# A change to a kernel

A Trainium2 kernel in raw Bass. Each change is traced through the code before it is run; then its result is given, and at the end why.

## The inputs

From the reference program:

~~~python
kernel_name = 'mk_gnn_resnorm_d2_gnn_r8_6b7390'
~~~

The reference program's inputs, by name, type and shape:

~~~text
x: float32 [1250, 512]
src: int32 [21250]
dst: int32 [21250]
edge_weight: float32 [21250]
node_vec1: float32 [1250, 1]
L0_gnn_f_w1: float32 [64, 16]
L0_gnn_f_b1: float32 [16]
L0_gnn_f_w2: float32 [16, 16]
L0_gnn_f_b2: float32 [16]
L0_gnn_s1_w: float32 [4, 16, 512]
L0_gnn_s1_b: float32 [4, 512]
L0_gnn_b1_w: float32 [4, 16, 512]
L0_gnn_b1_b: float32 [4, 512]
L0_gnn_wq: float32 [4, 512, 512]
L0_gnn_bq: float32 [4, 512]
L0_gnn_wk: float32 [4, 512, 512]
L0_gnn_bk: float32 [4, 512]
L0_gnn_wv: float32 [4, 512, 512]
L0_gnn_bv: float32 [4, 512]
L0_gnn_wo: float32 [4, 512, 512]
L0_gnn_bo: float32 [4, 512]
L0_gnn_s2_w: float32 [4, 16, 512]
L0_gnn_s2_b: float32 [4, 512]
L0_gnn_b2_w: float32 [4, 16, 512]
L0_gnn_b2_b: float32 [4, 512]
L0_gnn_m_w1: float32 [4, 512, 512]
L0_gnn_m_b1: float32 [4, 512]
L0_gnn_m_w2: float32 [4, 512, 512]
L0_gnn_m_b2: float32 [4, 512]
L1_gnn_weight: float32 [512, 512]
~~~

## The kernel

This version passes the check below. Parts that the changes do not touch are left out, as marked.

~~~python
# ... lines 1 to 4 stand in the diff
ALU = mybir.AluOpType
ACT = mybir.ActivationFunctionType
AX = mybir.AxisListType
F32 = mybir.dt.float32
F32R = mybir.dt.float32r
BF16 = mybir.dt.bfloat16
F16 = mybir.dt.float16
I32 = mybir.dt.int32
P = 128
N = 1250
NT = -(-N // P)
NP = NT * P
LAST = N - (NT - 1) * P
D = 512
KT = D // P
H = 4
DH = D // H
LAYERS = 4
# ... lines 23 to 25 left out
SCALE = float(DH) ** -0.5
ABSENT = -1e30
E = 21250
GK = 3
GE = GK * P
NG = -(-E // GE)
# ... lines 32 to 45 left out
AHEAD_PIECES = KT + 2
S1, S2, B1, B2, BV = range(5)
KINDS, CKINDS = 5, 4
BIAS_ROWS = 3 * LAYERS * KT
BIG = 3.0e38
COND_PART = (0, 0, 0, 1, 1, 2)
WEIGHT_PART = (0, 1, 2, 0, 1, 0)
START = NT
GAP = NT * N - 8 * NP
V_HEAD = NT * N - NT * 2 * D
ZERO_BY_DMA, ZERO_SOURCE = range(7), NT - 1
# ... lines 57 to 69 stand in the diff
ACT_GROUPS = tuple(j for j in range(8) if j != DVE_GROUP)
TWO_PI = 6.283185307179586
TURN = (6.28125, 2029.0 / 2 ** 20, TWO_PI - 6.28125 - 2029.0 / 2 ** 20)
# ... lines 73 to 83 left out
LBUFS = 4
assert H * NT % LBUFS == 0
QKO = KT
MLP1 = QKO + 3 * H
MLP2 = MLP1 + KT
JOBS_AT = {1: ("v0",), 2: ("v1",), 3: ("v2",), 4: ("qk0",), 5: ("qk1",), 6: ("v3",), 7: ("v4",), 8: ("qk2", "v5"),
           9: ("qk3", "v6", "qk4", "v7")}
# ... lines 91 to 94 left out
PER = dict(
# ... lines 96 to 99 left out
    scores_ready=H * NT, masked=H * NT, exped=H * NT, recip_ready=H * NT,
# ... lines 101 to 105 left out
    piece_hi=4 * H + 2 * KT, piece_split=4 * H + 2 * KT, pads_zero=3,
    bias_cur=1,
)
def build(nc, T, out):
    ctx = ExitStack()
    with ctx:
        def sb(name, shape, dt, c=ctx):
            return c.enter_context(nc.sbuf_tensor(name, shape, dt))
        def sem(name):
            return ctx.enter_context(nc.semaphore(name))
        w_dram = nc.dram_tensor("w_table", [NT, P, N], F32).ap()
        l_dram = nc.dram_tensor("l_table", [NT, P, N], F32).ap()
# ... lines 118 to 122 left out
        bias_all = sb("bias_all", [P, 3, LAYERS, KT], F32)
# ... lines 124 to 142 left out
        with ExitStack() as prep:
            row_raw = sb("row_raw", [KINDS + CKINDS * C16, LAYERS * D], F32, prep)
            row_part = [sb("row_part0", [KINDS + CKINDS * C16, LAYERS * D], BF16, prep)]
# ... lines 146 to 150 left out
        with ExitStack() as prep:
# ... lines 152 to 155 left out
            hcond = sb("hcond", [C16, NP], F32, prep)
        x = sb("x", [P, NT, D], F32)
        with ExitStack() as fin:
# ... lines 159 to 165 stand in the diff
            mw_lo = [sb("mw1_lo", [P, KT, D], F32R, mlp)]
        with ExitStack() as fin:
            res = sb("res", [P, 2, D], F32, fin)
            lw_hi = sb("lw_hi", [P, KT, D], F32R, fin)
            lw_lo = sb("lw_lo", [P, KT, D], F32R, fin)
        q_hi = sb("q_hi", [P, NP], F32R)
        q_lo = sb("q_lo", [P, NP], F32R)
        k_hi = sb("k_hi", [P, NP], F32R)
        k_lo = sb("k_lo", [P, NP], F32R)
# ... lines 175 to 180 left out
        rest_of_counts = sb("rest_of_counts", [P, GAP], F32)
        yT = sb("yT", [P, NT, 2, KT, P], F32R)
        with ExitStack() as prep:
            rest_of_weights = sb("rest_of_weights", [P, V_HEAD], F32, prep)
            with ExitStack() as load:
                iota_i = sb("iota_i", [P, NP], I32, load)
# ... lines 187 to 190 left out
            with ExitStack() as full:
                oh_src = sb("oh_src", [P, P], BF16, full)
                oh_dst = sb("oh_dst", [P, 4, N], BF16, full)
            onehot = sb("onehot", [P, SBUFS, GK, NP], BF16, prep)
# ... lines 195 to 216 left out
        with ExitStack() as prep:
            row_part += [sb(f"row_part{i}", [KINDS + CKINDS * C16, LAYERS * D], BF16, prep) for i in (1, 2)]
            bias_rows = sb("bias_rows", [BIAS_ROWS, P], F32, prep)
# ... lines 220 to 226 left out
        with ExitStack() as prep:
# ... lines 228 to 230 left out
            iota_h = sb("iota_h", [P, NP], F16, prep)
            dist = sb("dist", [P, 2, NP], F16, prep)
# ... lines 233 to 235 left out
        prob = sb("prob", [P, 3, NP], F32)
        ps = ctx.enter_context(nc.psum_tensor("ps", [P, 8 * 512], F32))
        def bank(b, lo=0, hi=512):
            return ps[:, b * 512 + lo:b * 512 + hi]
        S = {name: sem(name) for name in PER}
        piece_in = [sem(f"piece_in{i}") for i in range(2)]
        first_in = [sem(f"first_in{i}") for i in range(AHEAD_PIECES)]
        stacks1_in, stacks2_in, bo_in, b2_in = sem("stacks1_in"), sem("stacks2_in"), sem("bo_in"), sem("b2_in")
        noise_in, f_in, bias_in, x_in, src_in, weight_in, dst_in = (
            sem(n) for n in ("noise_in", "f_in", "bias_in", "x_in", "src_in", "weight_in", "dst_in"))
        pre_set, rows_in, rchain, row_parts, stack_out, stack_set, ones_set = (
            sem(n) for n in ("pre_set", "rows_in", "rchain", "row_parts", "stack_out", "stack_set", "ones_set"))
        pchain, dchain, f_set, sin_ready, emb_ready, hraw, hsilu = (
            sem(n) for n in ("pchain", "dchain", "f_set", "sin_ready", "emb_ready", "hraw", "hsilu"))
        cond_raw, cond_hi, cond_parts, cond_turned, cstack_set, iota_set, iota_cast = (
            sem(n) for n in ("cond_raw", "cond_hi", "cond_parts", "cond_turned", "cstack_set", "iota_set", "iota_cast"))
        zero_source, zero_dma, zero_pool, zero_act = (sem(n) for n in ("zero_source", "zero_dma", "zero_pool", "zero_act"))
        src_cast, off_made, dst_cast, edges_turned, bias_turned, bias_copied, eplan = (
            sem(n) for n in ("src_cast", "off_made", "dst_cast", "edges_turned", "bias_turned", "bias_copied", "eplan"))
# ... lines 255 to 265 stand in the diff
        fvar, x0_bn = sem("fvar"), sem("x0_bn")
        pool_passed, dve_passed, act_passed = sem("pool_passed"), sem("dve_passed"), sem("act_passed")
        z_ready, z_hi_done, z_split, pad_zero = (sem(n) for n in ("z_ready", "z_hi_done", "z_split", "pad_zero"))
        wt_in = [sem(f"wt_in{i}") for i in range(3)]
        wt_turned, wt_hi_done, wt_split, agg_ready, agg_added, res_ready = (sem(n) for n in ("wt_turned", "wt_hi_done", "wt_split", "agg_ready", "agg_added", "res_ready"))
        stored = [sem(f"stored{i}") for i in range(2)]
# ... lines 272 to 278 left out
        def wo_bank(h, t):
            return {NT - 4: 2, NT - 3: 3, NT - 2: 4}.get(t, 7) if h == H - 1 else 7
# ... lines 281 to 286 left out
        NCHUNKS = ((0, 512), (512, HALF), (HALF, HALF + 512), (HALF + 512, NP))
# ... lines 288 to 294 left out
        def pieces(h, g, r):
            if h == H - 1 and g == GROUPS - 1:
                return {0: [MLP1], 1: [MLP1 + 1], 3: [MLP1 + 2]}.get(r, [])
            if r == 1 and g == 0:
                return []
            if r == 3 and g == 0:
                return [QKO + 3 * h + 2]
# ... lines 302 to 307 stand in the diff
            raw = piece[:, n % 2, :]
            if n < QKO:
                return raw, wv_hi[:, n, :], wv_lo[:, n, :]
            if n >= MLP1:
                which, t = divmod(n - MLP1, KT)
                return raw, mw_hi[which][:, t, :], mw_lo[which][:, t, :]
            what = (n - QKO) % 3
            if what == 2:
                return raw, wo_hi[:], wo_lo[:]
            return raw.rearrange("p (t n) -> p t n", t=KT), wqk_hi[:, what], wqk_lo[:, what]
# ... lines 318 to 323 left out
        def _(sp):
# ... lines 325 to 328 left out
                sp.dma_start(dst[FULL_G:NG, 0:TAIL_E], src[rows:E].rearrange("(o e) -> o e", o=1)).then_inc(loaded, 16)
            sp.dma_start(dst_i[FULL_G:NG, TAIL_E:GE],
                         T["dst"][E - (GE - TAIL_E):E].rearrange("(o e) -> o e", o=1)).then_inc(dst_in, 16)
# ... lines 332 to 344 stand in the diff
            for s in S.values():
# ... lines 346 to 351 stand in the diff
            for k, name in enumerate(("s1_w", "s2_w", "b1_w", "b2_w")):
                rows = slice(KINDS + k * C16, KINDS + (k + 1) * C16)
                sp.dma_start(row_raw[rows, :].rearrange("j (l d) -> j l d", l=LAYERS),
# ... lines 355 to 359 left out
            for i, (lo, hi) in enumerate(((0, HALF), (HALF, N))):
# ... lines 361 to 381 left out
            def load_b2(l):
                sp.wait_ge(S["bo_added"], START + l * PER["bo_added"] + NT)
                sp.dma_start(bo_rows[:], T["L0_gnn_m_b2"][bass.ds(l, 1), :].broadcast_to([P, D])).then_inc(b2_in, 16)
            def piece_rows(l, n):
                if QKO <= n < MLP1:
                    h, what = divmod(n - QKO, 3)
# ... lines 388 to 391 left out
                name, t = ("L0_gnn_wv", n) if n < QKO else (("L0_gnn_m_w1", n - MLP1) if n < MLP2 else ("L0_gnn_m_w2", n - MLP2))
                return T[name][bass.ds(l, 1), t * P:(t + 1) * P, :].rearrange("o p n -> p (o n)")
            def load_piece(l, n):
                sp.wait_ge(S["piece_split"], START + l * PER["piece_split"] + n - 1)
                dst = piece[:, n % 2, :]
                if QKO <= n < MLP1 and (n - QKO) % 3 < 2:
                    dst = dst.rearrange("p (t n) -> p t n", t=KT)
                sp.dma_start(dst, piece_rows(l, n)).then_inc(piece_in[n % 2], 16)
            sp.wait_ge(zero_dma, 16 * (len(ZERO_BY_DMA) + 2))
# ... lines 401 to 403 left out
            for n in range(AHEAD_PIECES):
                sp.dma_start(first_raw(n), piece_rows(0, n)).then_inc(first_in[n], 16)
# ... lines 406 to 408 left out
            sp.dma_start(x[0:LAST, NT - 1, :], T["x"][(NT - 1) * P:N, :]).then_inc(x_in, 16)
            def store_weights(i):
                lo, hi = W_PARTS[i]
                sp.dma_start(w_dram[lo:hi].rearrange("t p n -> p t n"), CW[:, 1, lo:hi, :]).then_inc(w_stored[i], 16)
            sp.wait_ge(tables_done, 1)
# ... lines 414 to 449 stand in the diff
                        load_piece(l + 1, n)
                    sp.wait_ge(S["b2_added"], START + l * PER["b2_added"] + NT)
                    load_bo(l + 1)
            for l in range(LAYERS):
                layer(l, l < LAYERS - 1)
            sp.wait_ge(S["masked"], START + LAYERS * PER["masked"])
            for i in range(LBUFS):
                sp.wait_ge(l_in[i], 16 * (LAYERS * H * NT // LBUFS + 1))
            sp.dma_start(x0[:, 0:NT - 1, :], T["x"][0:(NT - 1) * P, :].rearrange("(t p) d -> p t d", p=P)).then_inc(x0_in, 16)
            sp.dma_start(x0[0:LAST, NT - 1, :], T["x"][(NT - 1) * P:N, :]).then_inc(x0_in, 16)
            sp.wait_ge(S["o_ready"], START + LAYERS * PER["o_ready"])
            sp.dma_start(lw_raw[:], T["L1_gnn_weight"].rearrange("(t p) d -> p t d", p=P)).then_inc(lw_in, 16)
            sp.wait_ge(pad_zero, 1)
            for j in range(NT):
                if j >= 3:
                    sp.wait_ge(wt_turned, 3 * (j - 2))
                sp.dma_start(prob[:, j % 3, 0:N], w_dram[j]).then_inc(wt_in[j % 3], 16)
# ... lines 467 to 473 left out
        def _(pool):
# ... lines 475 to 477 left out
            pool.iota(iota_i[:], [[1, NP]], base=0, channel_multiplier=0).then_inc(iota_set, 1)
# ... lines 479 to 481 left out
            for half_, t in ZERO_BY_POOL:
                pool.memset(CW[:, half_, t, :], 0.0).then_inc(zero_pool, 1)
# ... lines 484 to 493 left out
            pool.memset(sin_a[:, N - HALF:HALF], 0.0).then_inc(f_set, 1)
# ... lines 495 to 497 left out
            def link(m):
                link_n[0] += 1
                m.then_inc(pchain, 1)
                pool.wait_ge(pchain, link_n[0])
# ... lines 502 to 507 stand in the diff
                link(pool.tensor_tensor(c32[:, 1], c32[:, 0], cparts[:, :, 0, :], ALU.subtract))
                pool.tensor_copy(cparts[:, :, 3, :], c32[:, 1]).then_inc(cond_parts, 1)
                link(pool.tensor_copy(cparts[:, :, 4, :], c32[:, 1]))
                pool.wait_ge(cond_parts, 1)
                link(pool.tensor_tensor(c32[:, 1], c32[:, 1], cparts[:, :, 3, :], ALU.subtract))
# ... lines 513 to 518 left out
            def weigh(c, lo, hi):
                for part in range(3):
# ... lines 521 to 523 left out
                    m = pool.tensor_tensor(o, oh, wp.unsqueeze(3).to_broadcast([P, hi - lo, GK, WIN]), ALU.mult)
# ... lines 525 to 529 left out
            for c in range(NCH):
# ... lines 531 to 535 left out
                for work in between.get(c, ()):
                    work()
            pool.wait_ge(bias_copied, 1)
            def layer(l, ahead):
                def wait(name, n):
                    pool.wait_ge(S[name], START + l * PER[name] + n)
                def settled():
                    pool.sem_inc(pool_passed, 1)
# ... lines 544 to 547 left out
                    pool.tensor_scalar(rs[:, i:i + 1], mv[:, i, 1:2], EPS, None, ALU.add).then_inc(S["var_eps"], 1)
                    wait("var_eps", n + 1)
                    pool.tensor_tensor(rs[:, i:i + 1], rs[:, i:i + 1], half[:], ALU.pow).then_inc(S["rstd_ready"], 1)
# ... lines 551 to 556 stand in the diff
                    pool.tensor_tensor(x[:, t, :], x[:, t, :], bo_rows[:], ALU.add).then_inc(S["bo_added"], 1)
                def add_b2(t):
                    wait("centered", NT + t + 1)
                    pool.tensor_tensor(x[:, t, :], x[:, t, :], bo_rows[:], ALU.add).then_inc(S["b2_added"], 1)
                def h_rest(c, half_):
                    wait("h_relu", 2 * c + half_ + 1)
                    pool.tensor_tensor(hT_lo[:, c % 2, 2 * half_:2 * half_ + 2, :], h32[:, half_],
                                       hT_hi[:, c % 2, 2 * half_:2 * half_ + 2, :].bitcast(F32), ALU.subtract)\
# ... lines 565 to 568 left out
                pool.tensor_copy(bias[:], bias_all[:, :, bass.ds(l, 1), :].rearrange("p k o t -> p k (o t)")).then_inc(S["bias_cur"], 1)
                for t in range(NT - 1 if l else 0, NT):
                    rsqrt(t)
                    if l == 0 and t == EARLY_STATS - 1:
                        pool.wait_ge(tables_done, 1)
# ... lines 574 to 581 stand in the diff
                pool.wait_ge(bo_in, l * 16 + 16)
                for t in range(NT):
                    add_bo(t)
# ... lines 585 to 614 left out
            for l in range(LAYERS):
                layer(l, l < LAYERS - 1)
            pool.wait_ge(S["m2_ready"], START + LAYERS * NT)
            pool.memset(prob[:, :, N:NP], 0.0).then_inc(pad_zero, 1)
# ... lines 619 to 625 left out
        def _(act):
            act.wait_ge(iota_set, 1)
            for t in ZERO_BY_ACT:
                act.activation(CW[:, 0, t, :], nil[:].to_broadcast([P, N]), ACT.Copy).then_inc(zero_act, 1)
                if t == 0:
                    act.wait_ge(iota_set, 3)
                    act.activation(iota_h[:], iota_i[:], ACT.Copy).then_inc(iota_cast, 1)
                    act.wait_ge(src_in, 32)
                    act.activation(ef[:, 0, :], src_i[:], ACT.Copy).then_inc(src_cast, 1)
                    act.wait_ge(dst_in, 48)
                    act.activation(ef[:, 2, :], dst_i[:], ACT.Copy).then_inc(dst_cast, 1)
            act.wait_ge(iota_cast, 1)
            def distance(group, q):
                act.activation(dist[:, q % 2, :], iota_h[:], ACT.Abs, bias=eT[:, 0, GK - 1, group:group + 1], scale=-1.0)\
# ... lines 640 to 647 stand in the diff
                else:
                    act.wait_ge(rchain, i)
                act.activation(row_part[i][:], row_raw[:], ACT.Copy).then_inc(row_parts, 1)
# ... lines 651 to 657 stand in the diff
            def silu(i):
                lo, hi = NCHUNKS[i]
                act.wait_ge(hraw, i + 1)
                act.activation(hcond[:, lo:hi], ps[0:C16, (6 + i % 2) * 512:(6 + i % 2) * 512 + hi - lo], ACT.Silu, bias=f_b1[:, 0:1])\
                   .then_inc(hsilu, 1)
            def cond_copy():
                act.wait_ge(cond_raw, 1)
                raw = bank(7, 0, NT * C16).rearrange("p (t c) -> p t c", c=C16)
                act.activation(c32[:, 0], raw, ACT.Copy).then_inc(cond_hi, 1)
                act.activation(cparts[:, :, 0:3, :], raw.unsqueeze(2).to_broadcast([P, NT, 3, C16]), ACT.Copy).then_inc(cond_hi, 1)
            def cond_stack():
                act.wait_ge(cond_turned, 1)
                for b, lo, hi in ((6, 0, 8 * P), (7, 8 * P, NP)):
                    act.activation(cstack[0:SLOTS * C16, lo:hi], bank(b).bitcast(BF16)[0:SLOTS * C16, 0:hi - lo], ACT.Copy)\
                       .then_inc(cstack_set, 1)
            between = {6: (biases,), 8: (lambda: row_hi(0),), 13: (sines,), 17: (lambda: silu(0), lambda: silu(1)), 21: (lambda: row_hi(1),),
                       23: (lambda: silu(2), lambda: silu(3)), 28: (cond_copy,), 31: (lambda: row_hi(2),), 39: (cond_stack,),
                       **{44 + 2 * n: (lambda n=n: first_hi(n),) for n in range(AHEAD_PIECES)}}
            act.wait_ge(eplan, 2)
            flag = act.value_load(grow_i[0:1, NG:NG + 1], min_val=0, max_val=1)
            for n in range(NG):
                for work in between.get(n, ()):
# ... lines 680 to 682 left out
                with act.If(flag < 1):
# ... lines 684 to 686 left out
                    act.wait_ge(a_onehot, START + q)
                    if n + 1 < NG:
                        distance(n + 1 if (n + 1) % UNROLL_G != DVE_GROUP else n + 2, q + 1)
                    act.wait_ge(a_dist, START + q + 1)
                    act.wait_ge(e_sum, START + n - AHEAD)
                    act.activation(onehot[:, n % SBUFS, GK - 1, :], dist[:, q % 2, :], ACT.Relu, bias=1.0, scale=-1.0)\
                       .then_inc(a_onehot, 1)
            act.wait_ge(tables_done, 1)
# ... lines 695 to 697 left out
            def log_counts(n):
                t = L_ORDER[n]
                act.activation(CW[:, 0, t, :], CW[:, 0, t, :], ACT.Ln, bias=tiny[:], scale=2.0).then_inc(log_made, 1)
            def layer(l, ahead):
                def wait(name, n):
                    act.wait_ge(S[name], START + l * PER[name] + n)
                def y_hi_(n, after=0):
                    t = n % NT
                    wait("y_turned", after * PER["y_turned"] + n + 1)
                    if l == 0 and n < NT and not after:
                        weights_stored(t)
                    act.activation(y_tile(t)[0], bank(5 + n % 2).rearrange("p (k c) -> p k c", k=KT),
                                   ACT.Copy).then_inc(S["y_hi"], 1)
                def qk_hi_(h, c):
                    wait("qk_ready", GROUPS * h + c + 1)
                    if l == 0 and h == 0:
                        for i in QK_STORES.get(c, ()):
                            act.wait_ge(l_stored[i], 16 * L_STORES[i])
# ... lines 716 to 720 left out
                def v_hi_(t):
# ... lines 722 to 724 left out
                    act.activation(v_hi[:, t, :], bank(job_bank(f"v{t}")), ACT.Copy).then_inc(S["v_hi"], 1)
                def exp(i):
                    wait("masked", i + 1)
# ... lines 728 to 737 stand in the diff
                    if h == H - 1 and g == GROUPS - 1:
                        if r < 2:
                            wait("o_part", r + 1)
# ... lines 741 to 745 left out
                    act.activation(o, i, ACT.Copy).then_inc(S["pt_hi"], 1)
                def o_hi_(h, g):
                    wait("o_ready", GROUPS * h + g + 1)
                    wait("wo_ready", NT * h + 2 * g)
                    act.activation(oT_hi[:], bank(7, 0, PAIR), ACT.Copy).then_inc(S["o_hi"], 1)
# ... lines 751 to 762 left out
                def piece_hi(n, after=0):
                    if n < QKO or n >= MLP2:
                        wait("o_ready", H * GROUPS)
                    elif n >= MLP1:
                        wait("masked", H * NT)
                    elif (n - QKO) % 3 < 2:
                        wait("qk_ready", GROUPS * ((n - QKO) // 3 + after * H))
                    else:
# ... lines 771 to 777 stand in the diff
                    else:
                        qk_hi_(0, int(name[2:]))
                wait("m2_ready", 0)
                wait("bias_cur", 1)
                for t in range(1, NT):
                    if t > 1:
                        y_hi_(t)
                    for name in JOBS_AT.get(t, ()):
                        job_hi(name)
                    if l == 0:
                        for n in ACT_L_AT.get(t, ()):
                            log_counts(n)
# ... lines 790 to 793 left out
                for h in range(H):
                    for g in range(GROUPS):
# ... lines 796 to 801 left out
                        for r in range(5):
# ... lines 803 to 809 left out
                            for n in pieces(h, g, r):
                                piece_hi(n)
# ... lines 812 to 817 left out
                piece_hi(MLP2 - 1)
                y_hi_(NT + 1)
                o_hi_(H - 1, GROUPS - 1)
                for n in range(2):
                    piece_hi(MLP2 + n)
                for c in range(GROUPS):
# ... lines 824 to 829 left out
                    if c == 0:
                        for n in range(2, KT):
                            piece_hi(MLP2 + n)
                    elif ahead and c < GROUPS - 1:
                        piece_hi(2 * c - 2, 1)
                        piece_hi(2 * c - 1, 1)
# ... lines 836 to 838 left out
            for n in range(2):
                for i in ((0, 1, 2), (3,))[n]:
                    log_counts(i)
# ... lines 842 to 847 stand in the diff
                act.wait_ge(lw_turned, t + 1)
                act.activation(lw_hi[:, t, :], bank(5 + t % 2), ACT.Copy).then_inc(lw_hi_done, 1)
            for t in range(NT):
                act.wait_ge(x1_turned, t + 1)
                act.activation(y_tile(t)[0], bank(5 + t % 2).rearrange("p (k c) -> p k c", k=KT), ACT.Copy)\
                   .then_inc(x1_hi, 1)
                if t:
                    act.wait_ge(z_ready, t)
                    act.activation(z_hi[:, t - 1, :], bank(3 + (t - 1) % 2), ACT.Copy).then_inc(z_hi_done, 1)
            act.wait_ge(z_ready, NT)
            act.activation(z_hi[:, NT - 1, :], bank(3 + (NT - 1) % 2), ACT.Copy).then_inc(z_hi_done, 1)
            for j in range(NT):
                for r, (lo, hi) in enumerate(WT_ROUNDS):
# ... lines 861 to 864 left out
                    act.activation(WT_hi[:, j % 2, lo:hi, :], bank(5 + n % 2, 0, (hi - lo) * P).rearrange("p (k c) -> p k c", c=P),
                                   ACT.Copy).then_inc(wt_hi_done, 1)
        @block.vector
        def _(dve):
            dve.memset(ef[:, 3, :], 0.0).then_inc(pre_set, 1)
            dve.memset(CW[:, 1, ZERO_SOURCE, :], 0.0).then_inc(zero_source, 1)
# ... lines 871 to 876 left out
            def link(m):
                link_n[0] += 1
                m.then_inc(dchain, 1)
                dve.wait_ge(dchain, link_n[0])
            dve.wait_ge(dst_cast, 1)
            link(dve.tensor_reduce(gcol[:, 0:1], ef[:, 2, :], AX.X, ALU.min))
            link(dve.tensor_scalar(gcol[:, 0:1], gcol[:, 0:1], float(N - WIN), None, ALU.min))
            dve.tensor_scalar(ef[:, 1, :], ef[:, 2, :], gcol[:, 0:1], None, ALU.subtract).then_inc(off_made, 1)
# ... lines 885 to 909 left out
            def window(c, first):
                off = eT[:, 1, :, first].rearrange("p b g -> p g b")
# ... lines 912 to 927 left out
            dve.wait_ge(zero_dma, 16 * (len(ZERO_BY_DMA) + 2))
            def first_stats(t):
                dve.bn_stats(bn[:, t % 2, :], x[:, t, :]).then_inc(S["bn_done"], 1)
                dve.wait_ge(S["bn_done"], START + t + 1)
                dve.bn_aggr(mv[:, t, :], bn[:, t % 2, :]).then_inc(S["stats_ready"], 1)
            def groups(i):
                for j in range(UNROLL_G):
                    dve.wait_ge(e_sum, START + i * UNROLL_G + j + 1)
# ... lines 936 to 944 left out
                    dve.wait_ge(e_count, START + i * UNROLL_G + j)
# ... lines 946 to 974 left out
            def row_rest(i):
                dve.wait_ge(row_parts, i + 1)
                dve.tensor_tensor(row_raw[:], row_raw[:], row_part[i][:], ALU.subtract).then_inc(rchain, 1)
# ... lines 978 to 982 left out
            for i in range(NG // UNROLL_G - 1):
                for work in between.get(i, ()):
# ... lines 985 to 989 left out
            with dve.If(flag < 1):
                groups(NG // UNROLL_G - 1)
                dve.wait_ge(e_chain, START + 3 * NG)
                dve.wait_ge(e_count, START + NG)
            with dve.Else():
                with dve.Fori(0, NT) as s:
                    with dve.Fori(0, NG) as g:
                        for b in range(GK):
                            step = s * NG * GK + g * GK + b
                            dve.wait_ge(g_chain, START + 3 * step)
                            dve.tensor_scalar(oh_src[:], iota_h[:, bass.ds(s * P, P)], eT[:, 0, b, bass.ds(g, 1)],
                                              None, ALU.is_equal)
                            dve.tensor_scalar(oh_dst[:, 0, :], iota_h[:, 0:N], eT[:, 2, b, bass.ds(g, 1)],
                                              None, ALU.is_equal).then_inc(g_chain, 1)
                            dve.wait_ge(g_chain, START + 3 * step + 1)
                            for part in range(3):
                                m = dve.tensor_tensor(oh_dst[:, 1 + part, :], oh_dst[:, 0, :],
                                                      wpart[:, part, bass.ds(g, 1), b].to_broadcast([P, N]), ALU.mult)
                            m.then_inc(g_onehot, 1)
                            dve.wait_ge(g_sum, step + 1)
                            for k in range(2):
                                dst = CW[:, k, bass.ds(s, 1), :].rearrange("p o n -> p (o n)")
# ... lines 1012 to 1023 stand in the diff
                def rows_of(n):
                    if n < NT:
                        return y1[:, n % 3, :], 2 * (n % 2)
                    return y2[:, n % 2, :], 0
                def center(n):
# ... lines 1029 to 1036 left out
                    dve.scalar_tensor_tensor(out=y, in0=x[:, n % NT, :], scalar=mv[:, n, 0:1], in1=bank(b),
                                             op0=ALU.subtract, op1=ALU.mult).then_inc(S["centered"], 1)
                def norm(n):
# ... lines 1040 to 1042 left out
                    dve.scalar_tensor_tensor(out=y, in0=y, scalar=rs[:, n:n + 1], in1=bank(b + 1),
                                             op0=ALU.mult, op1=ALU.add).then_inc(S["y_ready"], 1)
                def y_lo_(n):
                    wait("y_hi", n + 1)
                    dve.tensor_tensor(y_tile(n % NT)[1], bank(5 + n % 2).rearrange("p (k c) -> p k c", k=KT),
                                      y_tile(n % NT)[0].bitcast(F32), ALU.subtract).then_inc(S["y_split"], 1)
                return wait, center, norm, y_lo_
            def layer(l, ahead):
                wait, center, norm, y_lo_ = normed(l)
                def settled():
                    dve.sem_inc(dve_passed, 1)
# ... lines 1054 to 1065 left out
                def qk_lo_(h, c):
                    wait("qk_hi", GROUPS * h + c + 1)
                    b, at = qk_bank(h, c), 0
                    for i, first_col, end in QK_PARTS[c]:
                        cols = slice(first_col, end)
                        m = dve.scalar_tensor_tensor(out=(q_lo, k_lo)[i][:, cols], in0=bank(b, at, at + end - first_col),
                                                     scalar=bias[:, i, h:h + 1], in1=(q_hi, k_hi)[i][:, cols].bitcast(F32),
                                                     op0=ALU.add, op1=ALU.subtract)
                        at += end - first_col
                    m.then_inc(S["qk_split"], 1)
                def v_lo_(t):
                    wait("v_hi", t + 1)
                    dve.tensor_tensor(v_lo[:, t, :], bank(job_bank(f"v{t}")), v_hi[:, t, :].bitcast(F32),
                                      ALU.subtract).then_inc(S["v_split"], 1)
                def mask(i):
                    wait("scores_ready", i + 1)
# ... lines 1082 to 1093 stand in the diff
                    wait("exped", i + 1)
                    dve.reciprocal(rinv[:, r], rsum[:, r]).then_inc(S["inverted"], 1)
                    wait("inverted", i + 1)
                    dve.scalar_tensor_tensor(out=rnorm[:, i % 8:i % 8 + 1], in0=nmax[:, r], scalar=-ABSENT * SCALE * 0.1, in1=rinv[:, r],
                                             op0=ALU.is_lt, op1=ALU.mult).then_inc(S["recip_ready"], 1)
                def pt_lo_(h, g, r):
# ... lines 1100 to 1103 left out
                    dve.tensor_tensor(lo, i, hi.bitcast(F32), ALU.subtract).then_inc(S["pt_split"], 1)
                def o_lo_(h, g):
                    wait("o_hi", GROUPS * h + g + 1)
                    dve.tensor_tensor(oT_lo[:], bank(7, 0, PAIR), oT_hi[:].bitcast(F32), ALU.subtract).then_inc(S["o_split"], 1)
                def add_wo(h, t):
# ... lines 1109 to 1115 left out
                    dve.scalar_tensor_tensor(out=x[:, t, :], in0=bank(wo_bank(h, t)), scalar=rnorm[:, i % 8:i % 8 + 1], in1=x[:, t, :],
                                             op0=ALU.mult, op1=ALU.add).then_inc(S["x_added"], 1)
                def add_mlp(t):
                    wait("m2_ready", t + 1)
# ... lines 1120 to 1125 stand in the diff
                        qk_lo_(0, int(name[2:]))
                wait("bias_cur", 1)
                for t in range(2, NT):
                    for name in JOBS_AT.get(t - 1, ()):
# ... lines 1130 to 1134 left out
                        norm(t + 2)
                    if l == 0:
                        if EARLY_STATS <= t + 3 < NT:
# ... lines 1138 to 1157 stand in the diff
                        i = NT * h + 2 * g + 2
                        if g:
                            recip(i - 2)
# ... lines 1161 to 1165 left out
                        for r in range(5):
# ... lines 1167 to 1178 left out
                            if r in (0, 2) and not (last and not more):
                                if g:
                                    add_wo(h, 2 * g - 2 + r // 2)
                                elif h:
# ... lines 1183 to 1190 stand in the diff
                            stats(NT + 2 * g - 2)
                            stats(NT + 2 * g - 1)
                    if h < H - 1:
# ... lines 1194 to 1233 left out
            def first(l, step):
                wait, center, norm, y_lo_ = normed(l)
                if step < 2:
                    center(step)
# ... lines 1238 to 1243 stand in the diff
                first(0, step)
            for l in range(LAYERS):
                layer(l, l < LAYERS - 1)
# ... lines 1247 to 1258 left out
            def norm_x1(t):
                dve.wait_ge(frstd, t + 1)
                dve.tensor_scalar(x[:, t, :], x[:, t, :], mv[:, t % 4, 0:1], rs[:, t % 4:t % 4 + 1], ALU.subtract, ALU.mult)\
                   .then_inc(x1_ready, 1)
            def z_lo_(t):
                dve.wait_ge(z_hi_done, t + 1)
                dve.tensor_tensor(z_lo[:, t, :], bank(3 + t % 2), z_hi[:, t, :].bitcast(F32), ALU.subtract).then_inc(z_split, 1)
            dve.wait_ge(S["x_mlp"], START + LAYERS * NT)
            dve.wait_ge(x0_in, 32)
            residual(0)
            for t in range(KT):
                dve.wait_ge(lw_hi_done, t + 1)
                dve.tensor_tensor(lw_lo[:, t, :], bank(5 + t % 2), lw_hi[:, t, :].bitcast(F32), ALU.subtract).then_inc(lw_split, 1)
# ... lines 1272 to 1276 left out
            for t in range(NT):
# ... lines 1278 to 1280 left out
                dve.tensor_tensor(y_tile(t)[1], bank(5 + t % 2).rearrange("p (k c) -> p k c", k=KT),
                                  y_tile(t)[0].bitcast(F32), ALU.subtract).then_inc(x1_split, 1)
# ... lines 1283 to 1289 left out
            def result(j):
# ... lines 1291 to 1294 left out
                dve.tensor_scalar(res[:, j % 2, :], x[:, j, :], mv[:, n % 4, 0:1], rs[:, n % 4:n % 4 + 1],
                                  ALU.subtract, ALU.mult).then_inc(res_ready, 1)
# ... lines 1297 to 1302 left out
            for j in range(NT):
                for r, (lo, hi) in enumerate(WT_ROUNDS):
                    n = 3 * j + r
                    dve.wait_ge(wt_hi_done, n + 1)
                    dve.tensor_tensor(WT_lo[:, j % 2, lo:hi, :], bank(5 + n % 2, 0, (hi - lo) * P).rearrange("p (k c) -> p k c", c=P),
                                      WT_hi[:, j % 2, lo:hi, :].bitcast(F32), ALU.subtract).then_inc(wt_split, 1)
# ... lines 1309 to 1314 left out
        def _(pe):
# ... lines 1316 to 1341 left out
            def turn_biases():
                pe.wait_ge(bias_in, 48)
                pe.transpose(bank(7, 0, BIAS_ROWS), bias_rows[:], ident[0:BIAS_ROWS, 0:BIAS_ROWS]).then_inc(bias_turned, 1)
            def hidden_cond(i):
                lo, hi = NCHUNKS[i]
                if i == 0:
                    pe.wait_ge(f_in, 16 * 5)
                    pe.wait_ge(emb_ready, 1)
                    pe.wait_ge(bias_copied, 1)
# ... lines 1351 to 1354 left out
                mm(ps[0:C16, (6 + i % 2) * 512:(6 + i % 2) * 512 + hi - lo], f_w1[rows, :], sin_a[rows, cols], True, True).then_inc(hraw, 1)
# ... lines 1356 to 1372 left out
            for n in range(NG):
                for work in between.get(n, ()):
                    work()
                with pe.If(flag < 1):
# ... lines 1377 to 1382 left out
                    if n % UNROLL_G != DVE_GROUP:
                        pe.wait_ge(a_onehot, START + n - n // UNROLL_G)
                    pe.wait_ge(e_chain, START + 3 * (n - 1))
                    pe.wait_ge(e_count, START + n - 1)
# ... lines 1387 to 1392 left out
            with pe.If(flag < 1):
                pe.wait_ge(e_chain, START + 3 * (NG - 1))
                pe.wait_ge(e_count, START + NG - 1)
            with pe.Else():
                with pe.Fori(0, NT) as s:
                    with pe.Fori(0, NG) as g:
                        for b in range(GK):
                            step = s * NG * GK + g * GK + b
                            pe.wait_ge(g_onehot, step + 1)
                            pe.wait_ge(g_chain, START + 3 * step)
# ... lines 1403 to 1408 left out
                pe.wait_ge(g_chain, START + 3 * NT * ET)
            pe.wait_ge(cstack_set, 2)
            def normed(l):
                def wait(name, n):
                    pe.wait_ge(S[name], START + l * PER[name] + n)
                def cond(n):
# ... lines 1415 to 1421 left out
                    elif n == NT:
                        wait("masked", H * NT)
# ... lines 1424 to 1428 left out
                def turn_y(n):
# ... lines 1430 to 1434 left out
                    if n in (NT, NT + 1):
                        wait("pt_split", PER["pt_split"] - 1 + n - NT)
# ... lines 1437 to 1443 left out
            def layer(l, ahead):
# ... lines 1445 to 1458 left out
                def qk(h, c):
# ... lines 1460 to 1462 left out
                    elif c < 3:
                        wait("masked", NT * h)
                    else:
                        wait("qk_split", GROUPS * h + c - 2)
                    if c == 0:
                        wait("piece_split", QKO + 3 * h + 2)
# ... lines 1469 to 1476 left out
                def values(t):
                    wait("y_split", t + 1)
                    job_bank_free(f"v{t}")
                    if t == 0:
                        wait("piece_split", QKO)
# ... lines 1482 to 1486 left out
                def scores(i, chunks):
                    for b in chunks:
                        if b in (0, 2, 3):
                            wait("masked", i if b == 2 else max(i - 1, 0))
                        lo, hi = max(b * 512, (i % 2) * N), min((b + 1) * 512, (i % 2 + 1) * N)
                        off = (i % 2) * N
# ... lines 1493 to 1527 left out
                def project(h, g, j):
# ... lines 1529 to 1534 left out
                    if g == 0 and j == 0:
                        wait("piece_split", QKO + 3 * h + 3)
                    cols = slice(j * P, (j + 1) * P)
                    mm3(bank(b), oT_hi[:, cols], oT_lo[:, cols], wo_hi[:], wo_lo[:], True, True).then_inc(S["wo_ready"], 1)
                def hidden(c, half_):
# ... lines 1540 to 1546 left out
                    if n == 0:
                        wait("piece_split", MLP2)
# ... lines 1549 to 1554 left out
                def mlp_out(t):
# ... lines 1556 to 1564 left out
                    if t == 0:
                        wait("piece_split", MLP2 + KT)
# ... lines 1567 to 1668 left out
            pe.wait_ge(tables_done, 1)
# ... lines 1670 to 1674 left out
            pe.wait_ge(S["y_split"], START + LAYERS * PER["y_split"])
# ... lines 1676 to 1744 left out
~~~

## The check

Each version is built for the chip and then run in the instruction-level simulator with its race detector on. The run must end, and the outputs must be finite and agree with the reference within bounds. A version can fail by a data race, a semaphore race, a deadlock, NaN or inf, wrong values, a read of memory that it has not written, or a refusal by the build. The simulator fills memory that was never written with NaN and refuses most reads of bytes that still belong to an earlier tile. The race detector takes semaphore waits and drains, with what follows from them, as order. Queue order serves between TensorE's matmuls and transposes, except in the row-tile case below; on another engine it does not order a compute instruction's write after an earlier compute instruction's read, whatever the distance. It also counts as data races, when nothing orders them, two engines on one PSUM bank and 32-partition quadrant, reads included; two matmuls from different row tiles of one tiling mode into one bank and quadrant; and two Pool instructions in which different Q7 cores both read or both write the same 16 partitions, the cores being counted from each operand's start partition. A wait on an engine's compute instruction covers its earlier compute instructions. Most reads of SBUF or PSUM bytes last written under another tensor's name are refused, padding included.

## Change 1, to the kernel above

~~~diff
--- before.py
+++ after.py
@@ -1,4 +1,3 @@
-import math
 from contextlib import ExitStack
 import concourse.bass as bass
 from concourse import mybir
@@ -57,13 +56,13 @@
 ZERO_BY_POOL = ((1, 7), (1, 8), (0, 9))
 ZERO_BY_ACT = range(9)
 W_PARTS = ((0, 2), (8, 10), (2, 4), (4, 6), (6, 8))
-L_ORDER = (4, 5, 6, 7, 8, 0, 1, 2, 3, 9)
-L_STORE = (0, 0, 1, 1, 2, 3, 3, 3, 3, 3)
-L_STORES = (2, 2, 1, 5)
+L_ORDER = (4, 5, 6, 7, 8, 9, 0, 1, 2, 3)
+L_STORE = (0, 0, 1, 1, 2, 2, 3, 4, 5, 6)
+L_STORES = (2, 2, 2, 1, 1, 1, 1)
 QK_STORES = {0: (0,), 1: (1,), 4: (2,)}
-ACT_L_AT = {1: (4,), 2: (5,), 3: (6,), 4: (7, 8), 5: (9,)}
+ACT_L_AT = {1: (6,), 2: (7,), 3: (8,), 4: (9,)}
+FALLS_AT = {"v0": (1, 2, 3), "qk2": (4,), "v5": (5,), "qk3": (6,), "qk4": (7, 8), "v7": (9,)}
 FALL = 2.0e27
-LN2 = math.log(2.0)
 EARLY_STATS = 5
 HALF = NP // 2
 DVE_GROUP = 0
@@ -159,7 +158,8 @@
             x0 = sb("x0", [P, NT, D], F32, fin)
         with ExitStack() as tables:
             CW = sb("CW", [P, 2, NT, N], F32, tables)
-        Lr = sb("Lr", [P, LBUFS, NP], F32)
+        Lr = sb("Lr", [P, LBUFS, N], F32)
+        after_l = sb("after_l", [P, LBUFS * (NP - N)], F32)
         with ExitStack() as mlp:
             y2 = sb("y2", [P, 2, D], F32, mlp)
             mw_hi = [sb("mw1_hi", [P, KT, D], F32R, mlp)]
@@ -255,11 +255,10 @@
         a_dist, a_onehot = sem("a_dist"), sem("a_onehot")
         e_win, e_parts, e_onehot, e_sum, e_count, e_chain = (sem(n) for n in ("e_win", "e_parts", "e_onehot", "e_sum", "e_count", "e_chain"))
         g_chain, g_onehot, g_sum = (sem(n) for n in ("g_chain", "g_onehot", "g_sum"))
-        tables_done, log_made, log_fell, l_made = (sem(n) for n in ("tables_done", "log_made", "log_fell", "l_made"))
+        tables_done, log_made, log_fell = (sem(n) for n in ("tables_done", "log_made", "log_fell"))
         w_stored = [sem(f"w_stored{i}") for i in range(len(W_PARTS))]
         x0_in = sem("x0_in")
         l_stored = [sem(f"l_stored{i}") for i in range(len(L_STORES))]
-        l_out = [sem(f"l_out{i}") for i in range(LBUFS)]
         l_in = [sem(f"l_in{i}") for i in range(LBUFS)]
         lw_in, lw_turned, lw_hi_done, lw_split = (sem(n) for n in ("lw_in", "lw_turned", "lw_hi_done", "lw_split"))
         fchain, fstats, frstd, x1_ready, x1_turned, x1_hi, x1_split = (sem(n) for n in ("fchain", "fstats", "frstd", "x1_ready", "x1_turned", "x1_hi", "x1_split"))
@@ -302,6 +301,10 @@
             if r == 1 and 0 < g < 3 and h < H - 1:
                 return [QKO + 3 * (h + 1) + g - 1]
             return []
+        def fallen(t):
+            return Lr[:, t, :] if t < LBUFS else CW[:, 0, t, :]
+        def is_query(n):
+            return QKO <= n < MLP1 and (n - QKO) % 3 == 0
         def first_raw(n):
             return wv_raw[:, n, :] if n < QKO else wqk_raw[:, n - QKO]
         def piece_parts(n):
@@ -332,13 +335,13 @@
             for s in counted_groups:
                 sp.sem_inc(s, START)
             sp.wait_ge(zero_source, 1)
-            for t in ZERO_BY_DMA:
-                sp.dma_start(CW[:, 1, t, :], CW[:, 1, ZERO_SOURCE, :]).then_inc(zero_dma, 16)
             zeros = CW[:, 1, ZERO_SOURCE, :].bitcast(BF16)
             sp.dma_start(stacks[0:SLOTS * C16, CKINDS:KINDS, :],
                          zeros[0:SLOTS * C16, 0:(KINDS - CKINDS) * D].rearrange("p (k d) -> p k d", d=D)).then_inc(zero_dma, 16)
             sp.dma_start(stacks[SLOTS * C16:STACK, S2 + 1:KINDS, :],
                          zeros[SLOTS * C16:STACK, 0:(KINDS - 1 - S2) * D].rearrange("p (k d) -> p k d", d=D)).then_inc(zero_dma, 16)
+            for t in ZERO_BY_DMA:
+                sp.dma_start(CW[:, 1, t, :], CW[:, 1, ZERO_SOURCE, :]).then_inc(zero_dma, 16)
             sp.wait_ge(ones_set, 1)
             sp.dma_start(stacks[SLOTS * C16:STACK, S1:S2 + 1, :],
                          cstack[SLOTS * C16:STACK, 0:2 * D].rearrange("p (k d) -> p k d", d=D)).then_inc(stack_set, 16)
@@ -346,6 +349,8 @@
                 sp.sem_inc(s, START)
             for s in piece_in:
                 sp.sem_inc(s, 16 * AHEAD_PIECES // 2)
+            for s in l_in:
+                sp.sem_inc(s, 16)
             for i, name in enumerate(("L0_gnn_bq", "L0_gnn_bk", "L0_gnn_m_b1")):
                 rows = slice(i * LAYERS * KT, (i + 1) * LAYERS * KT)
                 sp.dma_start(bias_rows[rows, :], T[name].rearrange("l (t p) -> (l t) p", p=P)).then_inc(bias_in, 16)
@@ -414,36 +419,23 @@
             for i in range(3):
                 store_weights(i)
             for n, t in enumerate(L_ORDER):
-                sp.wait_ge(log_made, n + 1)
-                sp.dma_start(l_dram[t], CW[:, 0, t, :]).then_inc(l_stored[L_STORE[n]], 16)
+                sp.wait_ge(log_fell, n + 1)
+                sp.dma_start(l_dram[t], fallen(t)).then_inc(l_stored[L_STORE[n]], 16)
                 if n in (1, 2):
                     store_weights(n + 2)
             for i, count in enumerate(L_STORES):
                 sp.wait_ge(l_stored[i], 16 * count)
-            for i in range(LBUFS):
-                sp.dma_start(Lr[:, i, 0:N], l_dram[i]).then_inc(l_in[i], 16)
             load_bo(0)
             def layer(l, ahead):
                 sp.wait_ge(S["m2_ready"], START + l * NT)
                 load_stacks(l, slice(S2, CKINDS, 2), slice(S2, CKINDS, 2), stacks2_in)
                 for n in range(AHEAD_PIECES, AHEAD_PIECES + 2):
                     load_piece(l, n)
-                if l == 0:
-                    for i in range(NT + 1):
-                        if i < NT:
-                            sp.wait_ge(l_made, i + 1)
-                            sp.dma_start(l_dram[i], Lr[:, i % LBUFS, 0:N]).then_inc(l_out[i % LBUFS], 16)
-                        if i:
-                            sp.wait_ge(l_out[(i - 1) % LBUFS], 16 * ((i - 1) // LBUFS + 1))
-                            sp.wait_ge(S["masked"], START + i)
-                            sp.dma_start(Lr[:, (i - 1) % LBUFS, 0:N], l_dram[(i + 3) % NT]).then_inc(l_in[(i - 1) % LBUFS], 16)
-                        if i == 4:
-                            load_piece(l, AHEAD_PIECES + 2)
                 if ahead:
                     sp.wait_ge(S["v_ready"], START + l * PER["v_ready"] + NT)
                     start_rows(l + 1)
                 load_b2(l)
-                for n in range(AHEAD_PIECES + 2 + (l == 0), PER["piece_split"]):
+                for n in range(AHEAD_PIECES + 2, PER["piece_split"]):
                     load_piece(l, n)
                 if ahead:
                     for n in range(AHEAD_PIECES):
@@ -502,6 +494,8 @@
             def first_rest(n):
                 pool.wait_ge(S["piece_hi"], START + n + 1)
                 _, hi, lo = piece_parts(n)
+                if is_query(n):
+                    link(pool.tensor_scalar(first_raw(n), first_raw(n), SCALE, None, ALU.mult))
                 pool.tensor_tensor(lo, first_raw(n), hi.bitcast(F32), ALU.subtract).then_inc(S["piece_split"], 1)
             def cond_rest():
                 pool.wait_ge(cond_hi, 2)
@@ -551,6 +545,8 @@
                 def rest(n, after=0):
                     wait("piece_hi", after * PER["piece_hi"] + n + 1)
                     raw, hi, lo = piece_parts(n)
+                    if is_query(n):
+                        link(pool.tensor_scalar(raw, raw, SCALE, None, ALU.mult))
                     pool.tensor_tensor(lo, raw, hi.bitcast(F32), ALU.subtract).then_inc(S["piece_split"], 1)
                 def add_bo(t):
                     wait("centered", t + 1)
@@ -574,8 +570,6 @@
                         for n in range(AHEAD_PIECES):
                             first_rest(n)
                 wait("y_turned", NT)
-                if l == 0:
-                    pool.wait_ge(log_made, NT)
                 settled()
                 for b in range(3):
                     pool.memset(prob[:, b, N:NP], 0.0).then_inc(S["pads_zero"], 1)
@@ -640,8 +634,9 @@
                    .then_inc(a_dist, 1)
             def biases():
                 act.wait_ge(bias_turned, 1)
-                act.activation(bias_all[:].rearrange("p k l t -> p (k l t)"), bank(7, 0, BIAS_ROWS), ACT.Copy)\
-                   .then_inc(bias_copied, 1)
+                of_all = bias_all[:].rearrange("p k l t -> p (k l t)")
+                act.activation(of_all[:, 0:LAYERS * KT], bank(7, 0, LAYERS * KT), ACT.Copy, scale=SCALE)
+                act.activation(of_all[:, LAYERS * KT:BIAS_ROWS], bank(7, LAYERS * KT, BIAS_ROWS), ACT.Copy).then_inc(bias_copied, 1)
             def row_hi(i):
                 if i == 0:
                     act.wait_ge(rows_in, 16 * (KINDS + CKINDS))
@@ -651,7 +646,7 @@
             def first_hi(n):
                 act.wait_ge(first_in[n], 16)
                 _, hi, _ = piece_parts(n)
-                act.activation(hi, first_raw(n), ACT.Copy).then_inc(S["piece_hi"], 1)
+                act.activation(hi, first_raw(n), ACT.Copy, scale=SCALE if is_query(n) else 1.0).then_inc(S["piece_hi"], 1)
             def sines():
                 act.wait_ge(sin_ready, 1)
                 act.activation(sin_a[:], sin_a[:], ACT.Sin).then_inc(emb_ready, 1)
@@ -728,10 +723,10 @@
                     buf = prob[:, i % 3, 0:N]
                     act.activation(buf, buf, ACT.Exp, bias=nmax[:, i % 4:i % 4 + 1], scale=-1.0,
                                    accum_out=rsum[:, i % 4:i % 4 + 1]).then_inc(S["exped"], 1)
-                    if l == 0 and i < NT:
-                        return
                     wait("masked", i + 1)
-                    act.dma_start(Lr[:, i % LBUFS, 0:N], l_dram[(i + LBUFS) % NT]).then_inc(l_in[i % LBUFS], 16)
+                    if l == 0 and i < LBUFS:
+                        act.wait_ge(l_stored[3 + i], 16)
+                    act.dma_start(Lr[:, i % LBUFS, :], l_dram[(i + LBUFS) % NT]).then_inc(l_in[i % LBUFS], 16)
                 def pt_hi_(h, g, r):
                     n = (GROUPS * h + g) * 5 + r
                     wait("turned", n + 1)
@@ -771,7 +766,7 @@
                         wait("wo_ready", NT * ((n - QKO) // 3))
                     act.wait_ge(piece_in[n % 2], (l + after) * 8 * PER["piece_split"] + 16 * (n // 2 + 1))
                     raw, hi, _ = piece_parts(n)
-                    act.activation(hi, raw, ACT.Copy).then_inc(S["piece_hi"], 1)
+                    act.activation(hi, raw, ACT.Copy, scale=SCALE if is_query(n) else 1.0).then_inc(S["piece_hi"], 1)
                 def job_hi(name):
                     if name[0] == "v":
                         v_hi_(int(name[1:]))
@@ -842,6 +837,8 @@
                 act.wait_ge(S["y_turned"], START + n + 1)
                 weights_stored(n)
                 act.activation(y_tile(n)[0], bank(5 + n % 2).rearrange("p (k c) -> p k c", k=KT), ACT.Copy).then_inc(S["y_hi"], 1)
+            for i in (4, 5):
+                log_counts(i)
             for l in range(LAYERS):
                 layer(l, l < LAYERS - 1)
             for t in range(KT):
@@ -1012,12 +1009,10 @@
                                 dve.tensor_tensor(dst, dst, ps[:, k * 1536:k * 1536 + N], ALU.add).then_inc(g_chain, 1)
                 dve.wait_ge(g_chain, START + 3 * NT * ET)
             dve.memset(viol[:], 0.0).then_inc(tables_done, 1)
-            def count_table(i):
-                buf = Lr[:, i % LBUFS, 0:N]
-                dve.wait_ge(l_in[i % LBUFS], 16 * (i // LBUFS + 1))
-                dve.scalar_tensor_tensor(out=buf, in0=buf, scalar=FALL, in1=buf, op0=ALU.mult, op1=ALU.min).then_inc(log_fell, 1)
-                dve.wait_ge(log_fell, i + 1)
-                dve.tensor_scalar(buf, buf, LN2, 1.0 / SCALE, ALU.subtract, ALU.mult).then_inc(l_made, 1)
+            def fall(n):
+                logs = CW[:, 0, L_ORDER[n], :]
+                dve.wait_ge(log_made, n + 1)
+                dve.scalar_tensor_tensor(out=fallen(L_ORDER[n]), in0=logs, scalar=FALL, in1=logs, op0=ALU.mult, op1=ALU.min).then_inc(log_fell, 1)
             def normed(l):
                 def wait(name, n):
                     dve.wait_ge(S[name], START + l * PER[name] + n)
@@ -1082,12 +1077,12 @@
                     if i >= 3:
                         g, j = divmod(i - 3, 2)
                         wait("turned", 5 * g + (5 if j else 3))
-                    if l == 0 and i < NT:
-                        dve.wait_ge(l_made, i + 1)
+                    if l == 0 and i < LBUFS:
+                        dve.wait_ge(log_fell, NT - LBUFS + i + 1)
                     dve.wait_ge(l_in[i % LBUFS], l * (16 * H * NT // LBUFS) + 16 * (i // LBUFS + 1))
                     settled()
                     off = (i % 2) * N
-                    dve.tensor_tensor_reduce(prob[:, i % 3, 0:N], ps[:, off:off + N], Lr[:, i % LBUFS, 0:N], -SCALE, BIG,
+                    dve.tensor_tensor_reduce(prob[:, i % 3, 0:N], ps[:, off:off + N], Lr[:, i % LBUFS, :], -1.0, BIG,
                                              ALU.add, ALU.min, nmax[:, i % 4:i % 4 + 1]).then_inc(S["masked"], 1)
                 def recip(i):
                     r = slice(i % 4, i % 4 + 1)
@@ -1120,6 +1115,9 @@
                     wait("b2_added", t + 1)
                     dve.tensor_tensor(x[:, t, :], bank(4 + 3 * (t % 2)), x[:, t, :], ALU.add).then_inc(S["x_mlp"], 1)
                 def job_lo(name):
+                    if l == 0:
+                        for n in FALLS_AT.get(name, ()):
+                            fall(n)
                     if name[0] == "v":
                         v_lo_(int(name[1:]))
                     else:
@@ -1138,20 +1136,13 @@
                             stats(t + 3)
                     elif t == 3:
                         stats(NT - 1)
-                if l == 0:
-                    for i in range(2):
-                        count_table(i)
                 for name in JOBS_AT[NT - 1]:
                     job_lo(name)
                 mask(0)
-                if l == 0:
-                    count_table(2)
                 recip(0)
                 v_lo_(8)
                 mask(1)
                 v_lo_(9)
-                if l == 0:
-                    count_table(3)
                 for h in range(H):
                     for g in range(GROUPS):
                         last, more = g == GROUPS - 1, h < H - 1
@@ -1183,8 +1174,6 @@
                                     add_wo(h - 1, NT - 2 + r // 2)
                             if r == 1 and not last:
                                 mask(i)
-                            if l == 0 and h == 0 and r in (2, 4) and 4 <= i + 1 + r // 4 < NT:
-                                count_table(i + 1 + r // 4)
                         if not last:
                             mask(i + 1)
                         if g and not last and not more:
@@ -1238,6 +1227,8 @@
                     norm(step)
                 else:
                     center(step)
+                    if l == 0 and step == 2:
+                        fall(0)
                     y_lo_(step - 2)
                     norm(step)
             for step in range(4):
~~~

### Trace

1. Diff in order.
- Constants: `L_ORDER`, `L_STORE`, `L_STORES`, `ACT_L_AT`, new `FALLS_AT`; `LN2` goes.
- SBUF: `Lr` becomes [P,4,1250], with a filler `after_l` of 120 floats.
- Semaphores: `l_made` and `l_out` go; seven `l_stored`.
- Helpers `fallen`, `is_query`.
- SP: the zero DMAs are reordered, `l_in` gets +16, stores wait on `log_fell`, and the layer-0 Lr loop goes.
- Pool: scales query pieces; the `log_made` wait goes.
- ACT: SCALE on query pieces and bq; `exp` prefetches from i=0; logs 4 and 5 precede the layers.
- DVE: `fall` replaces `count_table`; `mask` uses scale -1.0.

2. Layout. `CW` closes its stack before `Lr` is allocated, so both share a base. `Lr[:, t, :]` occupies floats 1250t to 1250t+1250, exactly `CW[:,0,t,:]` for t<4. `Lr` is 20000 B and `after_l` 480 B, together the old 20480 B, so `q_hi` stays at float 5120 and `GAP = NT*N - 8*NP` still holds. Is a `CW` name read after `Lr` overwrites it? `fall(6)` reads CW tile 0 and writes those same bytes as Lr 0; CW tile 1 is untouched until `fall(7)`. `mask` and the store then read under `Lr`. `after_l` is read on no printed line.

3. Log and fall counts. ACT makes logs 0..3 around the first two `y_hi`, then 4 and 5, then 6,7,8,9 at t=1,2,3,4: ten. DVE does fall 0 in `first(0, 2)`; 1,2,3 at v0; 4 at qk2; 5 at v5; 6 at qk3; 7,8 at qk4; 9 at v7. `JOBS_AT` runs these in that order, so `wait_ge(log_made, n + 1)` and the sequential `log_fell` values agree.

4. Can the SP chain lock? `store_weights(3)` follows `log_fell` 2 and `store_weights(4)` follows 3. Both come from v0 in DVE's t=2 trip, needing only `log_made` up to 4, which precede the layer. ACT's `weights_stored` for middle y tiles, about t=4 and 7 by byte offset, comes later. The tile mapping itself is left out. ACT's qk0 waits l_stored[0] (falls 0,1), qk1 waits [1] (falls 2,3), and qk4 waits [2] (falls 4,5 at t=8's jobs). DVE reaches each of these before the `lo` of the blocked job. No cycle appears.

5. Stores. `L_STORE` counts are 2,2,2,1,1,1,1, matching `L_STORES`. CW tiles 4 to 7 span floats 5000 to 10000, under q and k, and k_lo's last columns lie in tile 8. `QK_STORES` keeps the same gates; tile 9 merely joins group 2. `QK_PARTS` is left out, but tiles 4 to 8 keep their groups.

6. Masks of layer 0. mask(0) waits `log_fell` 7, mask(3) waits 10: falls 6..9, tiles 0..3. `l_in` is 16 from SP's `sem_inc`, and mask(0) needs 16. exp(0) adds 16, and mask(4) needs 32. The last trip, i=39, loads tile 43 % 10 = 3 into buffer 3 for the next layer's mask(3). Each buffer gets 10 loads a layer, and the final wait 16*(40+1) fits. Could a load's increment meet an earlier wait? Each load follows `masked` i+1, which follows that wait.

7. Prefetch hazards. exp(i), i<4, overwrites Lr i while SP's store may still be reading it; `act.wait_ge(l_stored[3 + i], 16)` closes this. Reads of DRAM tiles 4..7 follow ACT's waits on l_stored[0] and [1]; tiles 8 and 9 follow [2] at qk4; tiles 0..3 at i=6..9 follow the new waits. The Trainium skill's DMA page says only the full completion count shows that data has landed, and these waits take 16 per DMA.

8. Removed Pool wait. Pool zeroes `prob` pads, which may overlay prep tensors; the address of `tiny` is left out. Does `y_turned` NT still cover the logs? The transpose of y 9 reuses bank 6, so it must follow the split of y 7, which needs ACT's y_hi(7). That comes after log 9 at t=4, and a wait on an engine's compute instruction covers its earlier compute instructions. The bank wait sits in left-out `turn_y` lines, but `y_lo_` reads that same bank; the ordering survives the removal.

9. Removed SP loop. It carried waits on `l_out` and `masked`, and piece 8. Now ACT's `masked` and `l_stored` waits replace them, and piece 8 follows `load_b2`, as in layers 1..3. `load_b2` waits for `bo_added` NT, fed by Pool after `load_bo(0)`. SP reaches `load_bo(0)` after fall 9, which needs no bo rows. Piece 6 is first wanted at h=0, g=0, r=3, after the v7 job. No cycle.

10. Query scaling. ACT writes hi = rounded SCALE*raw. Pool waits `piece_hi`, scales raw in place, `link` waits on `pchain`, then lo = raw - hi. ACT's read is finished by then, and reload of the slot waits on `piece_split`. Pieces 4,7,10,13 are queries by `divmod(n - QKO, 3)`. The operands are SBUF from partition 0, so each Q7 core keeps its own partitions.

11. Bias. Columns 0:16 are bq, scaled; 16:48 are copied. The increment on the second activation covers the first, and PE waits for it before reusing bank 7.

12. Values. Old: -SCALE*(S + (f - ln2)/SCALE). New: -(SCALE*S + f). They differ by ln 2 everywhere, which cancels against `nmax`. For count 1, ln 2 > 0, so min keeps the log; an absent edge gives a log of tiny times 2e27. Assuming tiny near 1e-38, that is about 1.7e29, above the 8.8e27 threshold in `recip` and below BIG. `tiny`'s value is left out but unchanged.

13. Zero DMA reorder: printed waits take the full 16*9, and destinations are disjoint.

14. Weighing: no fault found. The riskiest new access is ACT's overwrite of Lr i while its store is in flight, closed by the `l_stored[3 + i]` wait; next is the Pool wait removal, covered through bank reuse. The forecast is a pass, with residual risk in left-out lines.

Verdict before the run: it passes the check (chance of passing: 82 in 100).

### Result

The version passed the check. It also gave the right result on a Trainium2 chip.

## Why change 1 passed

A near version failed with a data race:

~~~text
RaceCondition: Single-core race (core 0)
WRITE(x0) without proper synchronization with prior op READ(y2) which is PE instruction #10859, but this WRITE is only synchronized with PE instructions through #10829. The current op is SDMA packets on HWDGE queue of SP (qSPDynamicHW) engines 0,1,2,3,4,5,6,7,8,9,10,11,12,13 (#201 on engine 0).
Prior Instruction I-25272 :  PE Matmult wait:S[y_split]>=81 out=[dt.float32@ps_set+2560:[[4096, 128], [1, 128]]] in=[dt.float32@ident_set:[[128, 128], [1, 128]], dt.float32@y2_set:[[1024, 128], [1, 128]]] start_tensor_calc=True stop_tensor_calc=True is_transpose=True tile_size=(128, 128) tile_position=(0, 0) 
[cut]
~~~

From that version to this one:

~~~diff
--- before.py
+++ after.py
@@ -51,5 +51,5 @@
 WEIGHT_PART = (0, 1, 2, 0, 1, 0)
 START = NT
-GAP = NT * N - 4 * N - 4 * NP
+GAP = NT * N - 8 * NP
 V_HEAD = NT * N - NT * 2 * D
 ZERO_BY_DMA, ZERO_SOURCE = range(7), NT - 1
@@ -160,4 +160,5 @@
             CW = sb("CW", [P, 2, NT, N], F32, tables)
         Lr = sb("Lr", [P, LBUFS, N], F32)
+        after_l = sb("after_l", [P, LBUFS * (NP - N)], F32)
         with ExitStack() as mlp:
             y2 = sb("y2", [P, 2, D], F32, mlp)
~~~

The near version broke at the end of `Lr`. `x0` is [P, 10, 512], so it covers floats 0 to 5120 from the base it shares with `CW` and `Lr`. The narrowed `Lr` ends at 4*1250 = 5000. `after_l` adds 4*30 = 120 floats, so `y2` starts at 5120, just past `x0`.

Without that line `y2` starts at 5000 and its first 120 floats lie under `x0`'s tile 9. After the piece loads of the last layer, SP waits only for the last `masked` and for every `l_in` before it loads `x0`. That frees `Lr`, but the MLP phase of the last layer still turns `y2`.

The message names that pair: `WRITE(x0)` against a PE transpose reading `y2` into float 2560, which is bank 5. The write runs on engines 0 to 13. The DMA skill page takes the largest k up to 16 dividing the slowest dimension. For `x0[0:LAST, NT - 1, :]`, with 98 partitions, k is 14, so this is likely the tile 9 load.

The deciding rule comes from the message and the check: overlapping bytes need a wait chain from the PE read to the DMA write. Before change 1 the padded `Lr` of 4*1280 = 5120 floats protected `y2`. How the near version behaves on a chip was not run. The passing version was also right on a chip.

The trace in hindsight. The forecast was right. Step 2 decided the layout: it added 20000 B and 480 B back to the old 20480 B and so kept every later address. Step 1 called `after_l` a filler, and no step set `x0` (5120 floats) against `y2`, so the trace did not see why the 120 floats matter. Step 14 ranked other accesses as riskiest. Step 8 (`turn_y` waits, the place of `tiny`), step 5 (`QK_PARTS`) and step 12 (`tiny`'s value) rested on left-out lines. The pass settles these for the check, and the chip run agrees on the values.

To carry over. When a buffer is narrowed in a layout where another name overlays it, compare the end of every overlay with the new start of the next buffer. Then check that the waits before writing the overlay also cover that neighbour's readers.
